# A change to a kernel

A Trainium2 kernel in raw Bass. Each change is traced through the code before it is run; then its result is given, and at the end why.

## The inputs

The reference program's inputs, by name, type and shape:

~~~text
L0_attn_a_x: float32 [2, 1024, 128]
L0_attn_a_Wq: float32 [3, 128, 128]
L0_attn_a_bq: float32 [3, 128]
L0_attn_a_Wk: float32 [3, 128, 128]
L0_attn_a_bk: float32 [3, 128]
L0_attn_a_Wv: float32 [3, 128, 128]
L0_attn_a_bv: float32 [3, 128]
L0_attn_a_Wo: float32 [3, 128, 128]
L0_attn_a_bo: float32 [3, 128]
L0_attn_a_ln_g: float32 [3, 128]
L0_attn_a_ln_b: float32 [3, 128]
L0_attn_a_Wout: float32 [128, 384]
L0_attn_a_bout: float32 [128]
L0_attn_a_ln2_g: float32 [128]
L0_attn_a_ln2_b: float32 [128]
L0_attn_b_Wqkv: float32 [128, 384]
L0_attn_b_Wout: float32 [128, 128]
L0_ffn_Wqkv: float32 [6, 128, 3072]
L0_ffn_q_scale: float32 [6, 64]
L0_ffn_k_scale: float32 [6, 64]
L0_ffn_Wo: float32 [6, 1024, 128]
L0_ffn_ln_g: float32 [6, 128]
L0_ffn_ln_b: float32 [6, 128]
L0_ffn_W1: float32 [6, 128, 682]
L0_ffn_b1: float32 [6, 682]
L0_ffn_W2: float32 [6, 341, 128]
L0_ffn_b2: float32 [6, 128]
~~~

## The kernel

This version passes the check below. Parts that the changes do not touch are left out, as marked.

~~~python
from contextlib import ExitStack
import numpy as np
import concourse.bass as bass
from concourse import mybir
F32 = mybir.dt.float32
BF16 = mybir.dt.bfloat16
ALU = mybir.AluOpType
ACT = mybir.ActivationFunctionType
AX = mybir.AxisListType
P = 128
BATCH, SEQ = 2, 1024
TOK = BATCH * SEQ
HEADS, HD = 16, 8
QT = SEQ // P
QUADS = HEADS // 4
SCALES = 3
DEPTH = 6
TILES = BATCH * QT
LH, LD = 16, 64
INNER = LH * LD
WIN = 32
HID = 341
HCH = [(0, 128), (128, 128), (256, 85)]
XW_COLS = WIN + 1 + SEQ
LN_EPS = 1e-5
CH = 512
NEG = -1e30
START = 1
COMBO_Q = [0, 0, 0, 1, 1, 2]
COMBO_K = [0, 1, 2, 0, 1, 0]
MROW = 8 * len(COMBO_Q)
AROW = MROW + 3
CROWS = 9
STEPS = [(c, kt, max(CH * c, P * kt), CH * (c + 1) - max(CH * c, P * kt))
         for c in range(2) for kt in range(4 * c + 4)]
NSTEP = len(STEPS)
# ... lines 37 to 55 left out
ORDER = quad_order()
PLAN = (("causal", "a"), ("layers", 0), ("causal", "b"), ("layers", 1))
def build(nc, t, out, scratch):
    with ExitStack() as ctx:
        def sb(name, shape, dt=F32, stack=ctx):
            return stack.enter_context(nc.sbuf_tensor(name, shape, dt))
        names = {}
        def sem(name):
            if name not in names:
                names[name] = ctx.enter_context(nc.semaphore(name))
            return names[name]
        ps = ctx.enter_context(nc.psum_tensor("ps", [P, 8, CH], F32))
# ... lines 68 to 80 left out
        PLACE = (step, 6, 2, lnc[:], lnq[:])
        wide = ps[:, 6:8, :].rearrange("p x n -> p (x n)")
        def pair(bank):
            return ps[:, bank:bank + 2, :].rearrange("p x n -> p (x n)")
        def ln_mean(pe, k, src, place):
            chain, bank, v, centred, squares = place
            pe.wait_ge(chain, k)
            for x in range(2):
                last = nc.tensor.matmul(ps[:, bank + x, :], mean_w[:], src[:, x * CH:(x + 1) * CH], start=True, stop=True)
            last.then_inc(chain, 1)
        def ln_variance(pe, k, place):
            chain, bank, v, centred, squares = place
            pe.wait_ge(chain, k + 3)
            for x in range(QT):
                last = nc.tensor.matmul(ps[:, v, x:x + 1], squares[:, x * P:(x + 1) * P], mean_w[:, 0:1], start=True, stop=True)
            last.then_inc(chain, 1)
        def ln_spread(pe, k, place):
            chain, bank, v, centred, squares = place
            pe.wait_ge(chain, k + 7)
            for x in range(2):
                last = nc.tensor.matmul(ps[:, bank + x, :], ones_w[:], squares[:, x * CH:(x + 1) * CH], start=True, stop=True)
            last.then_inc(chain, 1)
        def ln_square(act, k, place):
            chain, bank, v, centred, squares = place
            act.wait_ge(chain, k + 2)
            nc.scalar.activation(squares, centred, ACT.Square).then_inc(chain, 1)
        def ln_deviation(act, k, place):
            chain, bank, v, centred, squares = place
            act.wait_ge(chain, k + 4)
            nc.scalar.activation(dev8[:, v - 2, :], ps[:, v, 0:QT], ACT.Sqrt, bias=eps_col[:, 0:1]).then_inc(chain, 1)
        def ln_centre(dve, k, src, place):
            chain, bank, v, centred, squares = place
            dve.wait_ge(chain, k + 1)
            nc.vector.tensor_tensor(centred, src, pair(bank), ALU.subtract).then_inc(chain, 1)
        def ln_factors(dve, k, place):
            chain, bank, v, centred, squares = place
            dve.wait_ge(chain, k + 5)
            nc.vector.reciprocal(rdev8[:, v - 2, :], dev8[:, v - 2, :]).then_inc(chain, 1)
            dve.wait_ge(chain, k + 6)
            nc.vector.tensor_tensor(squares.rearrange("p (x n) -> p x n", n=P), ident[:].unsqueeze(1).to_broadcast([P, QT, P]),
                                    rdev8[:, v - 2, :].unsqueeze(2).to_broadcast([P, QT, P]), ALU.mult).then_inc(chain, 1)
        def ln_scale(dve, k, dst, place, gain=None, shift=None):
            chain, bank, v, centred, squares = place
            dve.wait_ge(chain, k + 8)
            if gain is None:
                nc.vector.tensor_tensor(dst, centred, pair(bank), ALU.mult).then_inc(chain, 2)
            else:
                nc.vector.tensor_tensor(centred, centred, pair(bank), ALU.mult).then_inc(chain, 1)
                dve.wait_ge(chain, k + 9)
                nc.vector.tensor_scalar(dst, centred, gain, shift, ALU.mult, ALU.add).then_inc(chain, 1)
        def ln_pe(pe, k, src):
            ln_mean(pe, k, src, PLACE)
            ln_variance(pe, k, PLACE)
            ln_spread(pe, k, PLACE)
        def ln_act(act, k):
            ln_square(act, k, PLACE)
            ln_deviation(act, k, PLACE)
        def ln_dve(dve, k, src, dst, gain, shift):
            ln_centre(dve, k, src, PLACE)
            ln_factors(dve, k, PLACE)
            ln_scale(dve, k, dst, PLACE, gain, shift)
        LN = 10
# ... lines 143 to 151 left out
            def _(pe):
                for (k, place), src in zip(both, srcs):
                    ln_mean(pe, k, src, place)
                for k, place in both:
                    ln_variance(pe, k, place)
                for k, place in both:
                    ln_spread(pe, k, place)
            @block.scalar
            def _(act):
                for k, place in both:
                    ln_square(act, k, place)
                for k, place in both:
                    ln_deviation(act, k, place)
# ... lines 165 to 183 left out
            def _(sp):
                sp.dma_start(res[:], t["x"]).then_inc(const_in, 16)
                sp.dma_start(ident[:], t["ident"]).then_inc(const_in, 16)
                sp.dma_start(identb[:], t["identb"]).then_inc(const_in, 16)
                sp.wait_ge(const_in, 48)
            @block.gpsimd
            def _(pool):
                nc.gpsimd.memset(mean_w[:], 1.0 / P)
                nc.gpsimd.memset(ones_w[:], 1.0)
                nc.gpsimd.memset(eps_col[:], LN_EPS)
        def causal(kind):
            with ExitStack() as local:
                def lb(name, shape, dt=F32):
                    return sb(f"{kind}_{name}", shape, dt, local)
# ... lines 198 to 236 left out
                with nc.Block() as block:
                    @block.sync
                    def _(sp):
                        sp.dma_start(mask_q[:], t["mask_q"]).then_inc(setup_in, 16)
                        sp.dma_start(mask_k[:], t["mask_k"]).then_inc(setup_in, 16)
                        n = 32
                        if kind == "a":
                            for i, name in enumerate(("bout", "ln2_g", "ln2_b")):
                                sp.dma_start(cols2[:, i:i + 1], t[name].rearrange("(p a) -> p a", a=1)).then_inc(setup_in, 16)
                                n += 16
                        sp.wait_ge(setup_in, n)
                    @block.gpsimd
                    def _(pool):
                        nc.gpsimd.memset(vq[:, :, :, :], 0.0).then_inc(vq_ready, 1)
                        pool.wait_ge(vq_ready, 1)
                        nc.gpsimd.memset(vq[:, :, :, HD:HD + 1], 1.0)
                        for one in (s1_free, s2_free, pt_free, ot_free):
                            pool.sem_inc(one, START)
                        if kind == "b":
                            nc.gpsimd.memset(bqk[:, :, :], 0.0)
                            nc.gpsimd.memset(bvb[:], 0.0)
                    @block.vector
                    def _(dve):
                        nc.vector.memset(nm[:], 0.0).then_inc(s1_free, 3)
                    @block.scalar
                    def _(act):
                        nc.scalar.activation(lnc[:, 0:1], eps_col[:], ACT.Copy).then_inc(s2_free, 2)
                    @block.tensor
                    def _(pe):
                        nc.tensor.matmul(ps[:, 0, 0:P], ident_b(), ident_b(), start=True, stop=True).then_inc(pt_free, 1)
                loaded, stacked, parted = [0], [0], [0, 0]
                def load(sp, dst, src):
                    loaded[0] += 16
                    sp.dma_start(dst, src).then_inc(w_in, 16)
# ... lines 271 to 289 left out
                def stack(sp, dst, src):
                    stacked[0] += 16
                    sp.dma_start(dst, src).then_inc(stack_in, 16)
                zeroed = sem(k + "zeroed")
                with nc.Block() as block:
                    @block.gpsimd
                    def _(pool):
                        for i in range(2):
                            nc.gpsimd.memset(qs[i][:, :, :].bitcast(F32), 0.0).then_inc(zeroed, 1)
                            nc.gpsimd.memset(ks[i][:, :, :].bitcast(F32), 0.0).then_inc(zeroed, 1)
                    @block.sync
                    def _(sp):
                        load_ahead(sp, -1)
                        for i in range(2):
                            for a, (to, name) in enumerate(((qs[i], "crow_q"), (ks[i], "crow_k"))):
                                sp.wait_ge(zeroed, 2 * i + a + 1)
                                stack(sp, to[MROW:MROW + CROWS, :, :], t[name + kind])
# ... lines 307 to 309 left out
                def between(i, prepares):
# ... lines 311 to 326 left out
                    with nc.Block() as block:
# ... lines 328 to 395 left out
                            def part(a, n):
                                act.wait_ge(chains["qk"[a]], z["qk"[a]] + 2 + 2 * n)
                                nc.scalar.activation(parts[:, a, n, :], (rest if n else qkf)[a], ACT.Copy).then_inc(chains["qk"[a]], 1)
# ... lines 399 to 412 left out
                        def _(dve):
# ... lines 414 to 423 left out
                            if before:
# ... lines 425 to 430 left out
                                nc.vector.tensor_tensor(onm[:, :, :].rearrange("p x (h d) -> p x h d", d=HD), turned[:, :, :, 0:HD],
                                                        rden[:, :, :].unsqueeze(3).to_broadcast([P, QT, HEADS, HD]), ALU.mult).then_inc(step, 1)
                            if now or after:
                                dve.wait_ge(w_in, loaded[0])
                            def scale(a):
                                dve.wait_ge(chains["qk"[a]], z["qk"[a]] + 1)
                                nc.vector.tensor_scalar(qkf[a].rearrange("p (c n) -> p c n", c=2), ps[:, 2 * a:2 * a + 2, :],
                                                        bqk[:, w_after, a:a + 1], qscale if a == 0 else 1.0,
                                                        ALU.add, ALU.mult).then_inc(chains["qk"[a]], 1)
                            def subtract(a, n):
                                dve.wait_ge(chains["qk"[a]], z["qk"[a]] + 3 + 2 * n)
                                nc.vector.tensor_tensor(parts[:, a, 2, :] if n else rest[a], (rest if n else qkf)[a],
                                                        parts[:, a, n, :], ALU.subtract).then_inc(chains["qk"[a]], 1)
# ... lines 444 to 448 left out
                            if now:
                                dve.wait_ge(chains["v"], z["v"] + 1)
                                nc.vector.tensor_tensor(vrow[:, :, :], ps[:, 4:6, :].rearrange("p a (t n) -> p (a t) n", n=P),
                                                        bvb[:].unsqueeze(1).to_broadcast([P, QT, P]), ALU.add).then_inc(chains["v"], 1)
                            if after:
                                subtract(0, 1)
# ... lines 455 to 484 left out
                        def _(sp):
                            load_ahead(sp, i)
                        @block.gpsimd
                        def _(pool):
                            if not before:
                                return
                            u = i - 1
                            with pool.Fori(0, QUADS) as quad:
                                pool.wait_ge(pt_free, NSTEP * (4 * u + quad) + 1 + START)
                                nc.gpsimd.tensor_copy(vq[:, :, :, 0:HD],
                                                      vrow[:, :, bass.ds(quad * 4 * HD, 4 * HD)].rearrange("p t (j d) -> p t j d", d=HD)
                                                      ).then_inc(vq_ready, 1)
# ... lines 497 to 592 left out
        def ident_b():
            return identb[:]
        def layers(call):
            with ExitStack() as local:
                def lb(name, shape, dt=F32):
                    return sb(f"l{call}_{name}", shape, dt, local)
# ... lines 599 to 602 left out
                wo = lb("wo", [P, LH // 2, P])
                mh = lb("mh", [P, LH, P])
                w1 = lb("w1", [P, 2 * HID])
                w2 = lb("w2", [P, 3, P])
# ... lines 607 to 610 left out
                sc = lb("sc", [P, 2, LD])
                lmask = lb("lmask", [P, QT, 2 * WIN], BF16)
                sq = lb("sq", [P, 2, INNER])
                rc = lb("rc", [P, 2, INNER])
                rs = lb("rs", [P, 2, INNER])
                turns = [[rc[:, 0, :], rc[:, 1, :]], [lnc[:], lnq[:]]]
                qkn = lb("qkn", [P, 2, INNER])
                ss = lb("ss", [P, 2, LH])
                rn = lb("rn", [P, 2, LH])
                qt_ = lb("qt", [P, 2, LH // 2, P])
                kt_ = lb("kt", [P, LH // 2, WIN + SEQ])
                mx = lb("mx", [P, LH])
                pe_ = lb("pe", [P, LH, 2 * WIN])
                pn = lb("pn", [P, LH, 2 * WIN])
                rl = lb("rl", [P, LH])
                lsum = lb("lsum", [P, LH])
                ptl = lb("ptl", [P, LH // 2, P])
                xw = lb("xw", [P, 4, P])
                yb = lb("yb", [P, LH, CH])
                dev = lb("dev", [P, BATCH, QT])
                rdev = lb("rdev", [P, BATCH, QT])
# ... lines 632 to 636 left out
                def load_attn(sp, L):
                    sp.dma_start(wqk[:], t["lWqkv"][bass.ds(L, 1), :, 0:2 * INNER]).then_inc(a_in, 16)
                    sp.dma_start(wvt[:, :, :], t["lWvT"][bass.ds(L, 1)]).then_inc(a_in, 16)
                    sp.dma_start(wo[:, :, :], t["lWo"][bass.ds(L, 1)].rearrange("a (g p) o -> p (a g) o", p=P)).then_inc(a_in, 16)
                    sp.dma_start(sc[:, 0, :], t["q_scale"][bass.ds(L, 1), :].to_broadcast([P, LD])).then_inc(a_in, 16)
                    sp.dma_start(sc[:, 1, :], t["k_scale"][bass.ds(L, 1), :].to_broadcast([P, LD])).then_inc(a_in, 16)
                A_IN = 80
                def load_mlp(sp, L):
                    sp.dma_start(w1[:], t["lW1"][bass.ds(L, 1)]).then_inc(m_in, 16)
                    sp.dma_start(w2[:, 0:2, :], t["lW2"][bass.ds(L, 1), 0:2 * P, :].rearrange("a (g p) o -> p (a g) o", p=P)).then_inc(m_in, 16)
                    sp.dma_start(w2[0:85, 2, :], t["lW2"][bass.ds(L, 1), 2 * P:HID, :].rearrange("a p o -> p (a o)")).then_inc(m_in, 16)
                    for half in range(2):
                        for n, (h0, w) in enumerate(HCH):
                            sp.dma_start(b1[0:w, half, n:n + 1], t["lb1"][bass.ds(L, 1), half * HID + h0:half * HID + h0 + w].rearrange("a (p n) -> p (a n)", n=1)).then_inc(m_in, 16)
                    for n, name in enumerate(("lg", "lb", "lb2")):
                        sp.dma_start(gcols[:, n:n + 1], t[name][bass.ds(L, 1)].rearrange("a (p n) -> p (a n)", n=1)).then_inc(m_in, 16)
                M_IN = 12 * 16
                with nc.Block() as block:
                    @block.sync
                    def _(sp):
                        sp.dma_start(base[:, :, :, :], t["rot"]).then_inc(lin, 16)
                        sp.dma_start(lmask[:, :, :], t["lmask"]).then_inc(lin, 16)
                        load_attn(sp, 0)
                    @block.vector
                    def _(dve):
                        nc.vector.memset(xa[:, :, :], 0.0)
                        nc.vector.memset(xb[:, :, :], 0.0)
                        nc.vector.memset(kt_[:, :, 0:WIN], 0.0)
                M = {n: sem(c + n) for n in (
                    "mean_ready", "centred", "squared", "var_ready", "dev_done", "rdev_done", "diag_done", "spread_ready", "scaled",
                    "xn_done", "gate_ready", "a_ready", "gelu_done", "h_done", "w2_ready", "out_done")}
                S = {n: sem(c + n) for n in (
                    *(what + of for what in "qk" for of in ("_ready", "_squared", "_summed", "_read", "_rotated", "_unit", "_turned", "_placed")),
                    "sd_done", "rmax_done", "rn_done", "s_ready", "mx_done", "s_read", "exp_done", "sum_done", "rl_done", "p_done",
                    "p_turned", "p_placed", "xw_ready", "xw_done", "y_ready", "y_read_a", "y_read_v", "g_ready", "g_read", "mh_ready", "mh_read", "tables_done")}
                def scale_tables(pool):
                    for a in range(2):
                        full = sc[:, a, :].unsqueeze(1).to_broadcast([P, QT, LD])
                        nc.gpsimd.tensor_tensor(tab[:, 2 * a, :, :], base[:, 2 * a, :, :], full, ALU.mult).then_inc(S["tables_done"], 1)
                        for lo, hi in ((0, 32), (32, 0)):
                            part = sc[:, a, hi:hi + 32].unsqueeze(1).to_broadcast([P, QT, 32])
                            nc.gpsimd.tensor_tensor(tab[:, 2 * a + 1, :, lo:lo + 32], base[:, 2 * a + 1, :, lo:lo + 32], part, ALU.mult).then_inc(S["tables_done"], 1)
                with nc.Block() as block:
                    stream_norm(block, (rc[:, 0, :], rc[:, 1, :]),
                                [(xa[0:64, u, WIN:WIN + SEQ], xa[64:P, u, WIN + 1:WIN + 1 + SEQ]) for u in range(BATCH)])
                    @block.gpsimd
                    def _(pool):
                        pool.wait_ge(lin, 32)
                        pool.wait_ge(a_in, A_IN)
                        scale_tables(pool)
                    @block.sync
                    def _(sp):
                        pass
                with nc.Block() as block:
                    @block.gpsimd
                    def _(pool):
                        for one in (*S.values(), *M.values()):
                            pool.sem_inc(one, START)
                def project_qk(pe, done, t, a):
                    pe.wait_ge(*(done("q_read", t + 1) if a else done("k_read", t)))
                    for x in range(2):
                        last = nc.tensor.matmul(ps[:, x, :], xa[:, t // QT, WIN + t % QT * P:WIN + (t % QT + 1) * P],
                                                wqk[:, a * INNER + x * CH:a * INNER + (x + 1) * CH], start=True, stop=True)
                    last.then_inc(S["qk"[a] + "_ready"], 1)
                def square_qk(act, done, t, a):
                    act.wait_ge(*done("qk"[a] + "_ready", t + 1))
                    act.wait_ge(*done("qk"[a] + "_summed", t))
                    nc.scalar.activation(sq[:, a, :].rearrange("p (x n) -> p x n", x=2), ps[:, 0:2, :], ACT.Square).then_inc(S["qk"[a] + "_squared"], 1)
                def deviations(act, done, t):
                    act.wait_ge(*done("q_summed", t + 1))
                    act.wait_ge(*done("k_summed", t + 1))
                    nc.scalar.activation(ss[:, :, :], ss[:, :, :], ACT.Sqrt).then_inc(S["sd_done"], 1)
                def rotate_qk(dve, done, t, a):
# ... lines 710 to 715 left out
                    dsin = rs[:, a, :].rearrange("p (h d) -> p h d", d=LD)
                    nc.vector.tensor_tensor(dst, src, tab[:, 2 * a, t % QT, :].unsqueeze(1).to_broadcast([P, LH, LD]), ALU.mult)
                    for lo, hi in ((0, 32), (32, 0)):
                        ins = nc.vector.tensor_tensor(dsin[:, :, lo:lo + 32], src[:, :, hi:hi + 32],
                                                      tab[:, 2 * a + 1, t % QT, lo:lo + 32].unsqueeze(1).to_broadcast([P, LH, 32]), ALU.mult)
                    ins.then_inc(S["qk"[a] + "_read"], 1)
                def sum_qk(dve, done, t, a):
                    dve.wait_ge(*done("qk"[a] + "_squared", t + 1))
                    nc.vector.tensor_reduce(ss[:, a, :], sq[:, a, :].rearrange("p (h d) -> p h d", d=LD), AX.X, ALU.add).then_inc(S["qk"[a] + "_summed"], 1)
                def reciprocal_norms(dve, done, t):
                    dve.wait_ge(*done("sd_done", t + 1))
                    dve.wait_ge(*done("k_unit", t))
                    dve.wait_ge(*done("q_unit", t))
                    nc.vector.tensor_scalar(rn[:, :, :], ss[:, :, :], 1e-12, None, ALU.max).then_inc(S["rmax_done"], 1)
                    dve.wait_ge(*done("rmax_done", t + 1))
                    nc.vector.reciprocal(rn[:, :, :], rn[:, :, :]).then_inc(S["rn_done"], 1)
                def add_rotated(pool, done, t, a):
                    pool.wait_ge(*done("qk"[a] + "_read", t + 1))
                    nc.gpsimd.tensor_tensor(turns[t % 2][a], turns[t % 2][a], rs[:, a, :], ALU.add).then_inc(S["qk"[a] + "_rotated"], 1)
                def scale_to_unit(pool, done, t, a):
                    pool.wait_ge(*done("qk"[a] + "_rotated", t + 1))
                    pool.wait_ge(*done("rn_done", t + 1))
                    pool.wait_ge(*done("qk"[a] + "_turned", t))
                    nc.gpsimd.tensor_tensor(qkn[:, a, :].rearrange("p (h d) -> p h d", d=LD),
                                            turns[t % 2][a].rearrange("p (h d) -> p h d", d=LD),
                                            rn[:, a, :].unsqueeze(2).to_broadcast([P, LH, LD]), ALU.mult).then_inc(S["qk"[a] + "_unit"], 1)
                def signals(n0):
                    def done(name, n, per_tile=1):
                        return S[name], per_tile * n0 + n + START
                    return done
                with nc.Block() as block:
                    then = signals(0)
                    @block.tensor
                    def _(pe):
                        for a in range(2):
                            project_qk(pe, then, 0, a)
                    @block.scalar
                    def _(act):
                        for a in range(2):
                            square_qk(act, then, 0, a)
                        deviations(act, then, 0)
                    @block.vector
                    def _(dve):
                        for a in range(2):
                            rotate_qk(dve, then, 0, a)
                            sum_qk(dve, then, 0, a)
                        reciprocal_norms(dve, then, 0)
                    @block.gpsimd
                    def _(pool):
                        for stage in (add_rotated, scale_to_unit):
                            for a in range(2):
                                stage(pool, then, 0, a)
                with nc.Fori(0, DEPTH) as L:
                    def count(name, per_layer, n):
                        return M[name], L * per_layer + n + START
                    ln_place = ((rs[:, 0, :], rs[:, 1, :], 0), (lnc[:], lnq[:], 2))
                    def mean(pe, u):
                        if u:
                            pe.wait_ge(*count("scaled", BATCH, u))
                        for cc in range(2):
                            last = nc.tensor.matmul(ps[:, cc, :], mean_w[:], xb[:, u, WIN + cc * CH:WIN + (cc + 1) * CH], start=True, stop=True)
                        last.then_inc(M["mean_ready"], 1)
                    def centre(dve, u):
                        dve.wait_ge(*count("mean_ready", BATCH, u + 1))
                        nc.vector.tensor_tensor(ln_place[u][0], xb[:, u, WIN:WIN + SEQ], pair(0), ALU.subtract).then_inc(M["centred"], 1)
                    def squares_ln(act, u):
                        act.wait_ge(*count("centred", BATCH, u + 1))
                        nc.scalar.activation(ln_place[u][1], ln_place[u][0], ACT.Square).then_inc(M["squared"], 1)
                    def variance(pe, u):
                        pe.wait_ge(*count("squared", BATCH, u + 1))
                        for x in range(QT):
                            last = nc.tensor.matmul(ps[:, ln_place[u][2], x:x + 1], ln_place[u][1][:, x * P:(x + 1) * P], mean_w[:, 0:1], start=True, stop=True)
                        last.then_inc(M["var_ready"], 1)
                    def deviation(act, u):
                        act.wait_ge(*count("var_ready", BATCH, u + 1))
                        nc.scalar.activation(dev[:, u, :], ps[:, ln_place[u][2], 0:QT], ACT.Sqrt, bias=eps_col[:, 0:1]).then_inc(M["dev_done"], 1)
                    def factors(dve, u):
                        dve.wait_ge(*count("dev_done", BATCH, u + 1))
                        nc.vector.reciprocal(rdev[:, u, :], dev[:, u, :]).then_inc(M["rdev_done"], 1)
                        dve.wait_ge(*count("rdev_done", BATCH, u + 1))
                        nc.vector.tensor_tensor(ln_place[u][1].rearrange("p (x n) -> p x n", n=P), ident[:].unsqueeze(1).to_broadcast([P, QT, P]),
                                                rdev[:, u, :].unsqueeze(2).to_broadcast([P, QT, P]), ALU.mult).then_inc(M["diag_done"], 1)
                    def spread(pe, u):
                        pe.wait_ge(*count("diag_done", BATCH, u + 1))
                        for cc in range(2):
                            last = nc.tensor.matmul(ps[:, cc, :], ones_w[:], ln_place[u][1][:, cc * CH:(cc + 1) * CH], start=True, stop=True)
                        last.then_inc(M["spread_ready"], 1)
                    def normalise_ln(dve, u):
                        dve.wait_ge(m_in, M_IN * (L + 1))
                        dve.wait_ge(*count("spread_ready", BATCH, u + 1))
                        nc.vector.tensor_tensor(ln_place[u][0], ln_place[u][0], pair(0), ALU.mult).then_inc(M["scaled"], 1)
                        dve.wait_ge(*count("scaled", BATCH, u + 1))
                        nc.vector.tensor_scalar(ln_place[u][0], ln_place[u][0], gcols[:, 0:1], gcols[:, 1:2], ALU.mult, ALU.add).then_inc(M["xn_done"], 1)
                    with nc.Block() as block:
                        n0 = L * TILES
                        done = signals(n0)
                        def tile(t, stage, *args):
                            if 0 <= t < TILES:
                                stage(t, *args)
                        TURNS = range(-4, TILES + 1)
                        @block.sync
                        def _(sp):
                            load_mlp(sp, L)
                        @block.tensor
                        def _(pe):
                            shared = []
                            def product(t, a):
                                if t:
                                    project_qk(pe, done, t, a)
                            def transposes(what, t, src):
                                if shared:
                                    pe.wait_ge(*done(*shared[-1]))
                                for x in range(8):
                                    last = nc.tensor.transpose(ps[:, 2 + x // 4, (x % 4) * P:(x % 4 + 1) * P],
                                                               src[:, x * P:(x + 1) * P], ident[:])
                                last.then_inc(S[what + "_turned"], 1)
                                shared.append((what + "_placed", t + 1))
                            def transpose_qk(t, a):
                                pe.wait_ge(*done("qk"[a] + "_unit", t + 1))
                                transposes("qk"[a], t, qkn[:, a, :])
                            def transpose_p(t):
                                pe.wait_ge(*done("p_done", t + 1))
                                transposes("p", t, pn[:, :, :].rearrange("p h j -> p (h j)"))
                            def score(t, part):
                                if part == 0:
# ... lines 841 to 844 left out
                                    for x in range(2):
                                        nc.tensor.matmul(ps[:, 4 + x, :], identb[:],
                                                         lmask[:, t % QT, :].unsqueeze(1).to_broadcast([P, 8, 2 * WIN]),
                                                         start=True, stop=False, skip_group_check=True)
                                for h in range(8 * part, 8 * part + 8):
# ... lines 850 to 858 left out
                            def windows(t):
                                pe.wait_ge(S["mh_read"], L + 1 + START)
                                pe.wait_ge(*done("y_read_a", 2 * t, 2))
                                for w in range(2):
                                    o = t % QT * P + 32 * w
                                    last = nc.tensor.transpose(ps[:, 6, w * P:(w + 1) * P], xa[:, t // QT, o:o + P], ident[:])
                                last.then_inc(S["xw_ready"], 1)
# ... lines 866 to 878 left out
                            def project(t):
                                if t % 4 != 3:
                                    return
                                pe.wait_ge(*done("y_read_v", 2 * t + 2, 2))
                                pe.wait_ge(*done("y_read_a", 2 * t + 2, 2))
                                pe.wait_ge(*done(*shared[-1]))
                                for h in range(LH):
                                    last = nc.tensor.matmul(ps[:, 2, :], mh[:, h, :], yb[:, h, :], start=h == 0, stop=h == LH - 1)
                                last.then_inc(S["g_ready"], 1)
                                shared.append(("g_read", t + 1))
                            def ln_mean(t):
                                if t == TILES - 1:
                                    pe.wait_ge(*done("k_read", TILES))
                                    mean(pe, 0)
                            def ln_variance(t):
                                if t == TILES - 1:
                                    variance(pe, 0)
                            def ln_spread(t):
                                if t == TILES - 1:
                                    spread(pe, 0)
                            def head_weights():
                                for h in range(LH):
                                    e = 64 * (h % 2)
                                    last = nc.tensor.matmul(ps[:, 4 + h // 8 * 2 + h % 2, h % 8 // 2 * P:(h % 8 // 2 + 1) * P],
                                                            wvt[e:e + 64, h // 2, :], wo[e:e + 64, h // 2, :], start=True, stop=True)
                                last.then_inc(S["mh_ready"], 1)
# ... lines 905 to 923 left out
                        def _(act):
                            def squares(t, a):
                                if t:
                                    square_qk(act, done, t, a)
                            def norms(t):
                                if t:
                                    deviations(act, done, t)
                            def place_q(t):
                                act.wait_ge(*done("q_turned", t + 1))
                                act.wait_ge(*done("s_ready", max(t - 1, 0)))
                                nc.scalar.activation(qt_[:, t % 2, :, :].rearrange("p (x g) n -> p x (g n)", x=2), ps[:, 2:4, :], ACT.Copy).then_inc(S["q_placed"], 1)
                            def place_k(t):
                                act.wait_ge(*done("k_turned", t + 1))
                                if t >= QT:
                                    act.wait_ge(*done("s_ready", t - QT + 2))
                                for x in range(2):
                                    ins = nc.scalar.activation(kt_[:, 4 * x:4 * x + 4, WIN + t % QT * P:WIN + (t % QT + 1) * P],
                                                               ps[:, 2 + x, :].rearrange("p (g n) -> p g n", n=P), ACT.Copy)
                                ins.then_inc(S["k_placed"], 1)
                            def place_p(t):
                                act.wait_ge(*done("p_turned", t + 1))
                                act.wait_ge(*done("y_ready", 2 * t, 2))
                                nc.scalar.activation(ptl[:, :, :].rearrange("p (x g) n -> p x (g n)", x=2), ps[:, 2:4, :], ACT.Copy).then_inc(S["p_placed"], 1)
                            def place_windows(t):
                                act.wait_ge(*done("xw_ready", t + 1))
                                act.wait_ge(*done("y_ready", 2 * t, 2))
                                turned = ps[:, 6, 0:2 * P].rearrange("p (w n) -> p w n", n=P)
                                for r, e in ((0, 0), (1, 1), (0, 1), (1, 0)):
                                    ins = nc.scalar.activation(xw[64 * e:64 * e + 64, 2 * r:2 * r + 2, :], turned[64 * r:64 * r + 64], ACT.Copy)
                                ins.then_inc(S["xw_done"], 1)
                            def exponentials(t):
                                act.wait_ge(*done("s_read", t + 1))
                                nc.scalar.activation(pe_[:, :, :], pe_[:, :, :], ACT.Exp, scale=8.0).then_inc(S["exp_done"], 1)
                            def take_mixed(t, half):
                                act.wait_ge(*done("y_ready", 2 * t + half + 1, 2))
                                act.wait_ge(S["g_ready"], L * (TILES // 4) + t // 4 + START)
                                o = (t % 4) * P + half * 64
                                for w in range(2):
                                    ins = nc.scalar.activation(
                                        yb[:, :, o + 32 * w:o + 32 * w + 32].rearrange("p (g e) n -> p e g n", e=2)[:, 0],
                                        ps[:, 6, w * 256:(w + 1) * 256].rearrange("p (g n) -> p g n", n=WIN), ACT.Copy)
                                ins.then_inc(S["y_read_a"], 1)
                            def ln_square(t):
                                if t == TILES - 1:
                                    squares_ln(act, 0)
                            def ln_deviation(t):
                                if t == TILES - 1:
                                    deviation(act, 0)
                            def take_head_weights():
                                act.wait_ge(S["mh_ready"], L + 1 + START)
                                for g in range(2):
                                    ins = nc.scalar.activation(mh[:, 8 * g:8 * g + 8, :].rearrange("p (r e) n -> p e r n", e=2),
                                                               ps[:, 4 + 2 * g:6 + 2 * g, :].rearrange("p e (r n) -> p e r n", n=P), ACT.Copy)
                                ins.then_inc(S["mh_read"], 1)
                            for i in TURNS:
                                if i == -2:
                                    take_head_weights()
                                tile(i, place_p)
                                tile(i + 3, squares, 1)
                                tile(i + 2, place_q)
                                tile(i + 1, ln_square)
                                tile(i + 1, exponentials)
                                tile(i, take_mixed, 0)
                                tile(i + 2, place_k)
                                tile(i + 4, squares, 0)
                                tile(i + 1, ln_deviation)
                                tile(i, take_mixed, 1)
                                tile(i + 3, norms)
                                tile(i + 1, place_windows)
                        @block.gpsimd
                        def _(pool):
                            def add(t, a):
                                if t:
                                    add_rotated(pool, done, t, a)
                            def unit(t, a):
                                if t:
                                    scale_to_unit(pool, done, t, a)
                            for i in TURNS:
                                tile(i + 1, unit, 0)
                                tile(i + 1, unit, 1)
                                tile(i + 2, add, 0)
                                tile(i + 2, add, 1)
                        @block.vector
                        def _(dve):
                            def rotate(t, a):
                                if t:
                                    rotate_qk(dve, done, t, a)
                            def sum_squares(t, a):
                                if t:
                                    sum_qk(dve, done, t, a)
                            def norms(t):
                                if t:
                                    reciprocal_norms(dve, done, t)
                            def subtract_maxima(t):
                                dve.wait_ge(*done("s_ready", t + 1))
                                sc_ps = ps[:, 4:6, :].rearrange("p e (g j) -> p e g j", j=2 * WIN)
                                mxv = mx[:].rearrange("p (e g) -> p e g", e=2)
                                nc.vector.tensor_reduce(mxv, sc_ps, AX.X, ALU.max).then_inc(S["mx_done"], 1)
                                dve.wait_ge(*done("mx_done", t + 1))
                                nc.vector.tensor_tensor(pe_[:, :, :].rearrange("p (g e) j -> p e g j", e=2), sc_ps,
                                                        mxv.unsqueeze(3).to_broadcast([P, 2, LH // 2, 2 * WIN]), ALU.subtract).then_inc(S["s_read"], 1)
                            def sums(t):
                                dve.wait_ge(*done("exp_done", t + 1))
                                nc.vector.tensor_reduce(lsum[:], pe_[:, :, :], AX.X, ALU.add).then_inc(S["sum_done"], 1)
                                dve.wait_ge(*done("sum_done", t + 1))
                                nc.vector.reciprocal(rl[:], lsum[:]).then_inc(S["rl_done"], 1)
                            def normalise(t):
                                dve.wait_ge(*done("rl_done", t + 1))
                                dve.wait_ge(*done("p_turned", t))
                                nc.vector.tensor_tensor(pn[:, :, :], pe_[:, :, :], rl[:].unsqueeze(2).to_broadcast([P, LH, 2 * WIN]), ALU.mult).then_inc(S["p_done"], 1)
                            def take_mixed(t, half):
                                dve.wait_ge(*done("y_ready", 2 * t + half + 1, 2))
                                dve.wait_ge(S["g_ready"], L * (TILES // 4) + t // 4 + START)
                                o = (t % 4) * P + half * 64
                                for w in range(2):
                                    ins = nc.vector.tensor_copy(
                                        yb[:, :, o + 32 * w:o + 32 * w + 32].rearrange("p (g e) n -> p e g n", e=2)[:, 1],
                                        ps[:, 7, w * 256:(w + 1) * 256].rearrange("p (g n) -> p g n", n=WIN))
                                ins.then_inc(S["y_read_v"], 1)
                            def take_projected(t):
                                if t % 4 != 3:
                                    return
                                dve.wait_ge(S["g_ready"], L * (TILES // 4) + t // 4 + 1 + START)
                                o = WIN + (t % QT // 4) * CH
                                nc.vector.tensor_tensor(xb[0:64, t // QT, o:o + CH], ps[0:64, 2, :], xa[0:64, t // QT, o:o + CH], ALU.add)
                                nc.vector.tensor_tensor(xb[64:P, t // QT, o + 1:o + 1 + CH], ps[64:P, 2, :], xa[64:P, t // QT, o + 1:o + 1 + CH], ALU.add).then_inc(S["g_read"], 4)
                            def ln_centre(t):
                                if t == TILES - 1:
                                    dve.wait_ge(*done("q_rotated", TILES))
                                    dve.wait_ge(*done("k_rotated", TILES))
                                    centre(dve, 0)
                            def ln_factors(t):
                                if t == TILES - 1:
                                    factors(dve, 0)
                            def ln_scale(t):
                                if t == TILES - 1:
                                    normalise_ln(dve, 0)
                            for i in TURNS:
                                tile(i, take_mixed, 0)
                                tile(i + 1, sums)
                                tile(i + 3, sum_squares, 1)
                                tile(i + 2, ln_centre)
                                tile(i + 1, normalise)
                                tile(i + 1, ln_factors)
                                tile(i + 4, rotate, 0)
                                tile(i + 3, norms)
                                tile(i, take_mixed, 1)
                                tile(i, ln_scale)
                                tile(i + 4, sum_squares, 0)
                                tile(i + 2, subtract_maxima)
                                tile(i, take_projected)
                                tile(i + 4, rotate, 1)
                    with nc.Block() as block:
                        then = signals((L + 1) * TILES)
                        def ahead(pool):
                            for stage in (add_rotated, scale_to_unit):
                                for a in range(2):
                                    stage(pool, then, 0, a)
                        @block.sync
                        def _(sp):
                            load_attn(sp, L + 1)
                        @block.gpsimd
                        def _(pool):
                            pool.wait_ge(a_in, A_IN * (L + 2))
                            scale_tables(pool)
                            ahead(pool)
                        @block.tensor
                        def _(pe):
                            def hidden(c, g):
                                n = 3 * c + g
                                h0, w = HCH[g]
                                if g == 0:
                                    pe.wait_ge(*count("xn_done", BATCH, c // 2 + 1))
                                if n >= 2:
                                    pe.wait_ge(*count("h_done", 12, n - 1))
                                for half in (1, 0):
                                    last = nc.tensor.matmul(ps[0:w, 3 + 2 * (n % 2) + half, :], w1[:, half * HID + h0:half * HID + h0 + w],
                                                            ln_place[c // 2][0][:, (c % 2) * CH:(c % 2 + 1) * CH], start=True, stop=True)
                                    last.then_inc(M["gate_ready" if half else "a_ready"], 1)
                            def output(c):
                                pe.wait_ge(*count("h_done", 12, 3 * c + 3))
                                if c:
                                    pe.wait_ge(*count("out_done", 4, c))
                                for g, (h0, w) in enumerate(HCH):
                                    last = nc.tensor.matmul(ps[:, 7, :], w2[0:w, g, :], hh[0:w, c % 2, g, :], start=g == 0, stop=g == 2)
                                last.then_inc(M["w2_ready"], 1)
                            pe.wait_ge(m_in, M_IN * (L + 1))
                            mean(pe, 1)
# ... lines 1112 to 1135 left out
                            def gate(c, g):
                                w = HCH[g][1]
                                act.wait_ge(*count("gate_ready", 12, 3 * c + g + 1))
                                nc.scalar.activation(gl[0:w, c % 2, g, :], ps[0:w, 4 + 2 * ((3 * c + g) % 2), :], ACT.Gelu, bias=b1[0:w, 1, g:g + 1]).then_inc(M["gelu_done"], 1)
# ... lines 1140 to 1155 left out
                        def _(dve):
                            def products(c, first, end):
                                for g in range(first, end):
                                    n, w = 3 * c + g, HCH[g][1]
                                    dve.wait_ge(*count("gelu_done", 12, n + 1))
                                    dve.wait_ge(*count("a_ready", 12, n + 1))
                                    nc.vector.scalar_tensor_tensor(hh[0:w, c % 2, g, :], ps[0:w, 3 + 2 * (n % 2), :], b1[0:w, 0, g:g + 1], gl[0:w, c % 2, g, :], ALU.add, ALU.mult).then_inc(M["h_done"], 1)
                            def stream(c):
                                u, o = c // 2, WIN + (c % 2) * CH
                                dve.wait_ge(*count("w2_ready", 4, c + 1))
                                nc.vector.scalar_tensor_tensor(xa[0:64, u, o:o + CH], ps[0:64, 7, :], gcols[0:64, 2:3], xb[0:64, u, o:o + CH], ALU.add, ALU.add)
                                nc.vector.scalar_tensor_tensor(xa[64:P, u, o + 1:o + 1 + CH], ps[64:P, 7, :], gcols[64:P, 2:3], xb[64:P, u, o + 1:o + 1 + CH], ALU.add, ALU.add).then_inc(M["out_done"], 1)
# ... lines 1168 to 1187 left out
                with nc.Block() as block:
                    @block.sync
                    def _(sp):
                        sp.wait_ge(a_in, A_IN * (DEPTH + 1))
                    @block.vector
                    def _(dve):
                        r = res[:, :].rearrange("p (b n) -> p b n", b=BATCH)
                        nc.vector.tensor_tensor(r[0:64], r[0:64], xa[0:64, :, WIN:WIN + SEQ], ALU.add)
                        nc.vector.tensor_tensor(r[64:P], r[64:P], xa[64:P, :, WIN + 1:WIN + 1 + SEQ], ALU.add)
        for stage, which in PLAN:
            (causal if stage == "causal" else layers)(which)
        with nc.Block() as block:
            @block.sync
            def _(sp):
                sp.dma_start(out, res[:]).then_inc(out_done, 16)
                sp.wait_ge(out_done, 16)
def constants():
    f = np.float32
    def bf(a):
        u = np.asarray(a, f).view(np.uint32)
        return ((u + 0x7FFF + ((u >> 16) & 1)) >> 16).astype(np.uint16)
    def parts(a):
        a = np.asarray(a, f)
        out = []
        for _ in range(3):
            out.append((bf(a).astype(np.uint32) << 16).view(f))
            a = a - out[-1]
        return out
# ... lines 1216 to 1235 left out
    base_scale = (half + f(0.4 * LD)) / f(1.4 * LD)
    power = (np.arange(SEQ, dtype=f) - SEQ // 2) / f(WIN // 2)
    scale = base_scale[None, :] ** power[:, None]
    scale = np.concatenate([scale, scale], -1)
# ... lines 1240 to 1242 left out
    rot = np.ascontiguousarray(rot.reshape(4, QT, P, LD).transpose(2, 0, 1, 3))
    i = n % WIN
    j = np.arange(2 * WIN)
    ok = (j[None, :] >= i[:, None]) & (j[None, :] <= i[:, None] + WIN)
    lmask = np.repeat(np.where(ok, 0.0, NEG)[:, None, :], QT, 1)
    lmask[:WIN, 0, :WIN] = NEG
    return {"ident": np.eye(P, dtype=f), "identb": bf(np.eye(P)), "mask_q": mask_q,
            "mask_k": np.ascontiguousarray(mask_q.T), "rot": rot, "lmask": bf(lmask),
            "zero_row": np.zeros((1, P), f), **crow}
BF16_CONSTANTS = ("identb", "mask_q", "mask_k", "lmask", "crow_qa", "crow_ka", "crow_qb", "crow_kb")
def arrays(inputs):
    g = {k.replace("L0_", ""): np.asarray(v) for k, v in inputs.items()}
    def tr(a):
        return np.ascontiguousarray(np.swapaxes(a, -1, -2))
    def wrap(a):
        return np.concatenate([a, a[:1]])
    wv = g["ffn_Wqkv"][:, :, 2 * INNER:]
    wvt = np.ascontiguousarray(wv.reshape(DEPTH, P, LH // 2, P).transpose(0, 3, 2, 1))
    d = {"x": tr(g["attn_a_x"].reshape(TOK, P)),
         "WqT": tr(g["attn_a_Wq"]), "WkT": tr(g["attn_a_Wk"]), "WvT": tr(g["attn_a_Wv"]), "WoT": tr(g["attn_a_Wo"]),
# ... lines 1263 to 1271 left out
def kernel(**inputs):
# ... lines 1273 to 1276 left out
    t = {k[3:]: nc.dram_tensor(k, v.shape, mybir.dt.from_np(v.dtype), kind="ExternalInput").ap() for k, v in data.items()}
    out = nc.dram_tensor("out", (P, TOK), F32, kind="ExternalOutput").ap()
    scratch = nc.dram_tensor("scratch", (2, 2, 3, P, SEQ), BF16, kind="Internal").ap()
# ... lines 1280 to 1285 left out
~~~

## The check

Each version is built for the chip and then run in the instruction-level simulator with its race detector on. The run must end, and the outputs must be finite and agree with the reference within bounds. A version can fail by a data race, a semaphore race, a deadlock, NaN or inf, wrong values, a read of memory that it has not written, or a refusal by the build. The simulator fills memory that was never written with NaN and refuses most reads of bytes that still belong to an earlier tile.

## Change 1, to the kernel above

~~~diff
--- before.py
+++ after.py
@@ -998,7 +998,12 @@
                             def unit(t, a):
                                 if t:
                                     scale_to_unit(pool, done, t, a)
+                            def normalise(t):
+                                pool.wait_ge(*done("rl_done", t + 1))
+                                pool.wait_ge(*done("p_turned", t))
+                                nc.gpsimd.tensor_tensor(pn[:, :, :], pe_[:, :, :], rl[:].unsqueeze(2).to_broadcast([P, LH, 2 * WIN]), ALU.mult).then_inc(S["p_done"], 1)
                             for i in TURNS:
+                                tile(i + 1, normalise)
                                 tile(i + 1, unit, 0)
                                 tile(i + 1, unit, 1)
                                 tile(i + 2, add, 0)
@@ -1020,17 +1025,15 @@
                                 mxv = mx[:].rearrange("p (e g) -> p e g", e=2)
                                 nc.vector.tensor_reduce(mxv, sc_ps, AX.X, ALU.max).then_inc(S["mx_done"], 1)
                                 dve.wait_ge(*done("mx_done", t + 1))
+                                dve.wait_ge(*done("p_done", t))
                                 nc.vector.tensor_tensor(pe_[:, :, :].rearrange("p (g e) j -> p e g j", e=2), sc_ps,
                                                         mxv.unsqueeze(3).to_broadcast([P, 2, LH // 2, 2 * WIN]), ALU.subtract).then_inc(S["s_read"], 1)
                             def sums(t):
                                 dve.wait_ge(*done("exp_done", t + 1))
                                 nc.vector.tensor_reduce(lsum[:], pe_[:, :, :], AX.X, ALU.add).then_inc(S["sum_done"], 1)
                                 dve.wait_ge(*done("sum_done", t + 1))
+                                dve.wait_ge(*done("p_done", t))
                                 nc.vector.reciprocal(rl[:], lsum[:]).then_inc(S["rl_done"], 1)
-                            def normalise(t):
-                                dve.wait_ge(*done("rl_done", t + 1))
-                                dve.wait_ge(*done("p_turned", t))
-                                nc.vector.tensor_tensor(pn[:, :, :], pe_[:, :, :], rl[:].unsqueeze(2).to_broadcast([P, LH, 2 * WIN]), ALU.mult).then_inc(S["p_done"], 1)
                             def take_mixed(t, half):
                                 dve.wait_ge(*done("y_ready", 2 * t + half + 1, 2))
                                 dve.wait_ge(S["g_ready"], L * (TILES // 4) + t // 4 + START)
@@ -1063,7 +1066,6 @@
                                 tile(i + 1, sums)
                                 tile(i + 3, sum_squares, 1)
                                 tile(i + 2, ln_centre)
-                                tile(i + 1, normalise)
                                 tile(i + 1, ln_factors)
                                 tile(i + 4, rotate, 0)
                                 tile(i + 3, norms)
~~~

### Trace

1. The hunks in order.
 - Pool hunk: a new `normalise(t)` on Pool. It waits on `rl_done` and `p_turned`, reads `pe_` and `rl`, writes `pn` and increments `p_done`. It is called as `tile(i + 1, normalise)`, first in each turn, ahead of `unit` and `add`.
 - `subtract_maxima`: a new wait `done("p_done", t)` before the write of `pe_`.
 - `sums`: a new wait `done("p_done", t)` before the write of `rl`; the Vector `normalise` is removed with its two waits.
 - Vector turn list: `tile(i + 1, normalise)` is gone.

2. Operand legality. `pn`, `pe_` and `rl` are all made by `lb`, so they are SBUF F32 tensors. The output and first input are [128, 16, 64], and `rl` is broadcast to that shape. Pool may not touch PSUM, and nothing here is in PSUM. The same engine already runs `tensor_tensor` with `ALU.mult` and a broadcast operand in `scale_to_unit`. The form is legal.

3. Does Pool read `rl` or `pe_` before they are ready? `rl_done` at t+1+START follows the reciprocal, which follows `sum_done`, which follows `exp_done`. Both inputs are complete, and the wait is a semaphore one across engines.

4. Can `pe_` or `rl` be overwritten while Pool still reads them? The next write of `pe_` is `subtract_maxima(t+1)`, now behind `dve.wait_ge(*done("p_done", t))` with t+1 for t. The Exp in place waits for `s_read` of that tile, hence is behind it too. `rl` for t+1 is behind the same count in `sums`. `lsum` is not read by Pool. The WAR hazards are closed by these waits.

5. Is `pn` guarded against the transpose? The Pool wait `done("p_turned", t)` was moved with the block, and PE's `transpose_p` waits on `p_done` at t+1+START. Ordered.

6. Values of `p_done` at layer 0: START gives 1 and each tile adds 1. `subtract_maxima(0)` asks for 0+0+1 = 1, met at once. In layer 1 n0 = 16, it asks for 17, which is 1 plus 16 tiles. The counts agree.

7. Can the queues make progress with the new order on Pool? Pool in layer 0 goes through `TURNS = range(-4, 17)`.
 - i = -4: tile indices -3 and -2, nothing.
 - i = -3: -2 and -1, nothing.
 - i = -2: `unit` and `normalise` at -1, nothing; `add(0)` is skipped by `if t`.
 - i = -1: `normalise(0)`, then `unit(0)` skipped, then `add(1, 0)` and `add(1, 1)`.
 - i = 0: `normalise(1)`, `unit(1, 0)`, `unit(1, 1)`, `add(2, ...)`.
 So the first real Pool instruction of the turns waits for `rl_done` at 0+1+1 = 2.

8. Who raises `rl_done` to 2? Vector `sums(0)` at i = -1, after `dve.wait_ge(*done("exp_done", t + 1))`, asking for 2. `exp_done` reaches 2 by ACT's `exponentials(0)`, in turn i = -1 through `tile(i + 1, exponentials)`.

9. What stands before that on ACT? In turn -1 the list has `tile(i + 2, place_q)`, i.e. `place_q(1)`, ahead of `exponentials(0)`. Its line `act.wait_ge(*done("q_turned", t + 1))` asks for 1+1+1 = 3. The ACT queue is strict FIFO, so `exponentials(0)` cannot pass it.

10. Who raises `q_turned` to 3? START gives 1, the transpose of tile 0 gives 2, the transpose of tile 1 gives 3. `transpose_qk(1, 0)` first does `pe.wait_ge(*done("qk"[a] + "_unit", t + 1))`, asking `q_unit` for 3. `q_unit` holds 1 from START and 1 from tile 0's `scale_to_unit` in the block before the loop, that is 2. The third comes only from Pool's `unit(1, 0)` in turn 0.

11. `unit(1, 0)` lies behind `normalise(0)` of turn -1 on the same Pool queue. It also needs `q_rotated` at 3, from `add(1, 0)`, which again is behind `normalise(0)`. The cycle is: Pool `normalise(0)` → `rl_done` → `exp_done` → ACT `place_q(1)` → `q_turned` → PE → `q_unit` → Pool `unit(1, 0)` → Pool `normalise(0)`.

12. Could another increment break it? `q_unit` has no other source in layer 0: `ahead` runs only in the later block, and the START increments were made once. PE's turn list is left out, but whatever its order, the printed wait in `transpose_qk` remains. `score` is partly left out and the cycle does not use it. In the old code Pool's turn -1 held only `add(1)`, with no dependence on the softmax, and so the cycle is new.

13. Weighing: operands, counts and buffer reuse hold. The Pool queue order closes a wait cycle on every schedule, in the first layer at the first tile. Nothing in the new accesses races before it. The forecast is that the simulator stops with all engines waiting.

Verdict before the run: it deadlocks (chance of passing: 3 in 100).

### Result

The version deadlocked.

~~~text
DeadlockException: Deadlock detected!
simulate(): machine quiescent with 13 timeline(s) still parked — deadlock:
  Core 0: DVE waits for PL, PL waits for DVE.
  The program has branches, so an instruction said to be still to come may never run.
  Core 0: DVE is stuck at I-14093 (EventSemaphore, just before kernel.py:717): l0q_rotated (Sem144) is 2 and must be >= 3. PL I-13815 (TensorTensor, kernel.py:734) would add 1, but comes 3 instructions after I-13809, where PL is stuck; 15 more instructions would add to it.
  Core 0: PL is stuck at I-13809 (RegisterAlu, just before kernel.py:1004): l0rl_done (Sem164) is 1 and must be >= 2. DVE I-14122 (Reciprocal, kernel.py:1036) would add 1, but comes 17 instructions after I-14093, where DVE is stuck; 15 more instructions would add to it.
  Core 0: PE is stuck at I-11062 (Matmult, kernel.py:698): l0q_read (Sem143) is 3 and must be >= 4. DVE I-14079 (TensorTensor, kernel.py:719) adds 1 on each pass of its loop, and DVE is stuck in that loop at I-14093; 15 more instructions would add to it.
  Core 0: ACT is stuck at I-13165 (EventSemaphore, just before kernel.py:704): l0k_ready (Sem148) is 3 and must be >= 4. PE I-10962 (Matmult, kernel.py:698) adds 1 on each pass of its loop, and PE is stuck in that loop at I-11062; 15 more instructions would add to it.
  ... the rest is left out
~~~

## Trying a fix

Step 11 found it: Pool at `normalise(0)` wants `l0rl_done` 2 and has 1. The message shows the shorter loop: DVE wants `l0q_rotated` 3 from `add(1, 0)`, queued behind it. `normalise(t)` must follow `unit(t + 1)` and `add(t + 1)`; turn t does.

~~~diff
--- before.py
+++ after.py
@@ -1004,9 +1004,9 @@
                                 nc.gpsimd.tensor_tensor(pn[:, :, :], pe_[:, :, :], rl[:].unsqueeze(2).to_broadcast([P, LH, 2 * WIN]), ALU.mult).then_inc(S["p_done"], 1)
                             for i in TURNS:
-                                tile(i + 1, normalise)
                                 tile(i + 1, unit, 0)
                                 tile(i + 1, unit, 1)
                                 tile(i + 2, add, 0)
                                 tile(i + 2, add, 1)
+                                tile(i, normalise)
                         @block.vector
                         def _(dve):
~~~

Pool now runs `unit(1)`, `add(2)`, then `normalise(0)`. Those units and adds need only Vector work through turn -2, while `sums(0)` stands in turn -1, so both loops open. `subtract_maxima(1)` then waits for `normalise(0)`, which does not depend on it. All 16 tiles still run, and the `p_done` counts and buffer guards are unchanged. The remaining risk is the left-out PE turn list, whose order likely matches ACT's placements. Chance of passing: 91 in 100.

The patched version passed the check.

The run ended with right values and no reported race; the patched version was not run on a chip. The patch cures both loops and keeps the multiply on Pool. It also puts `normalise(t)` behind both `add(t + 2)` calls, which the cause does not ask for. The forecast said that the units and adds need only Vector work, but `unit(1, a)` also waits for `q_turned` or `k_turned` of tile 0, which PE raises. The forecast's word about the PE turn list was a guess at left-out lines. No other printed place needs mending.

## Why change 1 failed

An in-order queue cannot reach an increment that stands behind its own unmet wait. The rule comes from the code and the message. In the passing kernel `normalise` was on Vector, so Pool's queue held no wait on a softmax semaphore ahead of its adds. A chip would hang too: the Trainium skill's "Debugging Trainium Hangs" names unsatisfiable semaphore waits as a cause, and the Pool and Vector queues are FIFO.

The trace in hindsight. Steps 7 to 11 decided it, and they hold: Pool parks at `normalise(0)` ahead of `add(1, 0)` and `unit(1, 0)`. The cycle followed there, through ACT `place_q(1)` and `q_unit`, holds in the printed code but is not the one reported. ACT was parked earlier, in `squares(2, 1)`. Step 11 named `add(1, 0)` behind `normalise(0)` but did not follow it to Vector `rotate(2, 0)`, whose wait was left out of print. The patched version removes both cycles, and its pass bears out in the simulator the reuse and count checks of steps 4 to 6.

To carry over. When a stage moves to another engine's in-order queue, list what stands behind its first wait there and check whether the producer it waits for, or anything ahead of that producer on its own queue, needs one of those instructions. Do this for the first pipeline turns with real tile numbers.
